# A change to a kernel

A Trainium2 kernel in raw Bass. Each change is traced through the code before it is run; then its result is given, and at the end why.

## The inputs

From the reference program:

~~~python
kernel_name = 'mk_hybrid_d1_jaxref_r8_b96e72'
~~~

The reference program's inputs, by name, type and shape:

~~~text
L0_attn_a_input_data: float32 [16, 256, 128]
L0_attn_a_qk: float32 [128, 128]
L0_attn_a_ov: float32 [128, 128]
L0_attn_b_ln1_g: float32 [128]
L0_attn_b_ln1_b: float32 [128]
L0_attn_b_w_in: float32 [128, 512]
L0_attn_b_w_conv: float32 [256, 4]
L0_attn_b_b_conv: float32 [256]
L0_attn_b_w_xproj: float32 [256, 96]
L0_attn_b_w_dt: float32 [64, 256]
L0_attn_b_b_dt: float32 [256]
L0_attn_b_A_log: float32 [256, 16]
L0_attn_b_Dp: float32 [256]
L0_attn_b_w_out: float32 [256, 128]
L0_attn_b_ln2_g: float32 [128]
L0_attn_b_ln2_b: float32 [128]
L0_attn_b_w_ff1: float32 [128, 512]
L0_attn_b_b_ff1: float32 [512]
L0_attn_b_w_ff2: float32 [512, 128]
L0_attn_b_b_ff2: float32 [128]
L0_ffn_Wg: float32 [128, 8]
L0_ffn_W1: float32 [8, 128, 256]
L0_ffn_W2: float32 [8, 256, 128]
~~~

## The kernel

This version passes the check below. Parts that the changes do not touch are left out, as marked.

~~~python
from contextlib import ExitStack
import concourse.bass as bass
from concourse import mybir
P = 128
ALU = mybir.AluOpType
ACT = mybir.ActivationFunctionType
AX = mybir.AxisListType.X
F32 = mybir.dt.float32
BF16 = mybir.dt.bfloat16
I32 = mybir.dt.int32
EPS = 1e-5
MASKED = -1e30
DIGITS = 15
class Chain:
    def __init__(self, eng, sem):
        self.eng, self.sem = eng, sem
        self.base, self.i, self.per, self.trips, self.k = 0, None, 0, 0, 0
    def loop(self, i, per, trips):
        self.base += self.k
        self.i, self.per, self.trips, self.k = i, per, trips, 0
    def end(self):
        assert self.k == self.per, (self.k, self.per)
        self.base += self.per * self.trips
        self.i, self.k = None, 0
    def step(self, ins):
        ins.then_inc(self.sem, 1)
        self.k += 1
    def wait(self):
        at = self.base + self.k
        self.eng.wait_ge(self.sem, at if self.i is None else self.i * self.per + at)
    def link(self, ins):
        self.step(ins)
        self.wait()
def hybrid_kernel(nc, x_in, qk, ov, ln1_g, ln1_b, w_in, w_conv, b_conv, w_xproj, w_dt, b_dt, A_log, Dp, w_out,
                  ln2_g, ln2_b, w_ff1, b_ff1, w_ff2, b_ff2, Wg, W1, W2, out, normed_rows, routed_out):
    B, S, D = x_in.shape
    T = B * S
    NT = T // P
    E = Wg.shape[1]
# ... lines 40 to 42 left out
    RT = NT + E - 1
    TURNS = -(-NT // 3)
    DI, TAPS = w_conv.shape
    NB = DI // P
# ... lines 47 to 50 left out
    G = 512
    NG = T // G
    GT = G // P
# ... lines 54 to 57 left out
    R8 = 8
    WIDE = 96
    LOW = 6
    assert NT * E == 256 and RT % 6 == 3 and NT % 6 == 2 and FF == 2 * DI and TAPS == GT and S == 2 * P
    with ExitStack() as ctx:
        def sb(name, shape, dt=F32):
            return ctx.enter_context(nc.sbuf_tensor(name, shape, dt))
        def sem(name):
            return ctx.enter_context(nc.semaphore(name))
        bank = [ctx.enter_context(nc.psum_tensor(f"bank{k}", [P, 512], F32)) for k in range(4)]
        decay_ps = ctx.enter_context(nc.psum_tensor("decay_ps", [P, 2, NB, G], F32))
        bank += [decay_ps[:, s, b, :] for s in range(2) for b in range(NB)]
        bank = [b[:, :] for b in bank]
        X = sb("X", [P, NT, D])
        r_delta = sb("r_delta", [P, NB, T])
        r_du = sb("r_du", [P, NB, T])
        r_xm = sb("r_xm", [P, NB, T])
        r_zs = sb("r_zs", [P, NB, T])
        delta, du, xm, zs = r_delta, r_du, r_xm, r_zs
# ... lines 77 to 79 left out
        XN = r_zs[:, 0, :].rearrange("p (j d) -> p j d", j=NT)
        hot_place = r_zs[:, 0, 0:NT * P // 2].bitcast(BF16).rearrange("p (q s r) -> p q s r", q=NT // R8, r=R8)
        hot_tile = r_zs[:, 0, NT * P // 2:(P + NT) * NT // 2].bitcast(BF16).rearrange("p (q k r) -> p q k r",
                                                                                      q=NT // R8, r=R8)
# ... lines 84 to 95 stand in the diff
        bff2_mid = early[0:3, 2368:2368 + D // 2].bitcast(BF16)
        bff2_low = early[0:3, 2432:2432 + D]
        work = sb("work", [P, max(6144, 2048 + B * SP_)])
        def carve(at, *shape):
# ... lines 100 to 103 left out
            v = work[:, at:at + n]
# ... lines 105 to 113 left out
        wg_rows = early[:, 2560:2560 + D * E]
        xsT_t = [carve(4352, G), carve(5504, G)]
        xs = carve(0, 2, GT, P)
# ... lines 117 to 160 left out
        source = sb("source", [P, NT], I32)
# ... lines 162 to 164 left out
        etab = sb("etab", [P, RT // 3], I32)
# ... lines 166 to 169 left out
        base = sb("base", [P, 3])
# ... lines 171 to 179 left out
        gate = sb("gate", [P, NT])
# ... lines 181 to 221 left out
        bff2_parts = sb("bff2_parts", [3, D], BF16)
# ... lines 223 to 226 left out
        s_tables = sem("s_tables")
# ... lines 228 to 248 left out
        s_conv_ps = sem("s_conv_ps")
        class Turn:
            def __init__(self, tag):
# ... lines 252 to 285 stand in the diff
        m_xc_ps = sem("m_xc_ps")
        m_x1_ps = sem("m_x1_ps")
        m_taps = sem("m_taps")
# ... lines 289 to 321 left out
        d_turn = Turn("d")
        d_h_ps = sem("d_h_ps")
        d_h = sem("d_h")
        d_y_ps = sem("d_y_ps")
# ... lines 326 to 333 stand in the diff
            return col(v, 2).broadcast_to([P, E, NT])
        def over_experts(v):
            return col(v, 1).broadcast_to([P, E, NT])
        def by_tile(v):
            return v.rearrange("p e j -> p j e")
        c_rows = routed_out[0:N * T // D, :].rearrange("(n a) d -> n (a d)", n=N)
# ... lines 340 to 342 left out
        def rows(routed, i):
            return routed[bass.ds(i * (3 * P), 3 * P), :].rearrange("(k p) d -> p k d", p=P)
        def slot(i, kind):
            return i % 2 * 2 * GT + kind * GT
        def apart(eng, semaphore, value):
            eng.wait_ge(semaphore, value)
            eng.sem_inc(s_passed, 1)
# ... lines 350 to 360 left out
        BEHIND = 3
# ... lines 362 to 367 left out
        def _(sp):
            for q in range(4):
                a, b = q * NT // 4, (q + 1) * NT // 4
                sp.dma_start(X[:, a:b, :], x_tiles[:, a:b, :]).then_inc(s_x[q], 16)
            sp.dma_start(qk_s[:, :], qk).then_inc(s_attn_w, 16)
            sp.dma_start(ov_s[:, :], ov).then_inc(s_attn_w, 16)
            sp.dma_start(wg_rows, Wg.rearrange("(a d) e -> a (d e)", a=1).broadcast_to([P, D * E])).then_inc(
                s_router, 16)
            def experts(n):
                for e in range(E):
                    sp.dma_start(W1s[:, E - 1 - e, :], W1[e]).then_inc(s_experts[n], 16)
                    sp.dma_start(W2s[:, E - 1 - e], W2[e].rearrange("(c p) d -> p c d", p=P)).then_inc(
                        s_experts[n], 16)
            experts(0)
            def ld(dst, src):
                sp.dma_start(dst, src).then_inc(s_weights, 16)
            with nc.allow_non_contiguous_dma(reason="small weights"):
                sp.wait_ge(s_wide, 1)
                sp.dma_start(Wg_s[:, 0:E], Wg).then_inc(s_router, 16)
# ... lines 387 to 399 left out
                ld(bff2_s, b_ff2.rearrange("(a d) -> a d", a=1).broadcast_to([3, D]))
            def keep_normed(f):
                sp.wait_ge(f.turn.xs, 1)
                sp.dma_start(normed_rows.rearrange("(j p) d -> p j d", p=P), XN).then_inc(f.kept, 16)
            def routed_tiles(f):
                def store(i):
                    sp.wait_ge(f.y, i + 2)
                    sp.dma_start(rows(routed_out, i), ry).then_inc(f.stored, 16)
                sp.sem_inc(f.stored, 16)
                with sp.Fori(0, RT // 3) as i:
                    store(i)
            keep_normed(ffn[0])
            routed_tiles(ffn[0])
            for g in range(NG):
                sp.wait_ge(m_dt, g + 1)
                sp.dma_start(c_rows[:, tokens_of(g)], proj[R + N:PR, g % 2]).then_inc(s_c_rows[g % 2], 16)
            for s in range(2):
                sp.wait_ge(s_c_rows[s], 16 * NG // 2)
            for m in range(STEPS):
                g, n = m // N, m % N
                if m > 2:
                    sp.wait_ge(c_hC, m - 2)
                sp.dma_start(C_bc[m % 3], c_rows[n:n + 1, tokens_of(g)].broadcast_to([P, G])).then_inc(s_C[m % 3], 16)
                if g == NG - 1 and n == Y_TURNS[1] + 4:
                    sp.wait_ge(c_yd, NB * (NG - 1))
                    sp.dma_start(wff1_s, w_ff1).then_inc(s_ff, 16)
# ... lines 426 to 438 stand in the diff
            def slot_tables():
                pool.iota(places, [[1, P], [0, R8]], base=0, channel_multiplier=0,
                          allow_small_or_imprecise_dtypes=True).then_inc(s_tables, 1)
                pool.iota(tiles_k, [[1, NT], [0, R8]], base=0, channel_multiplier=0,
                          allow_small_or_imprecise_dtypes=True).then_inc(s_tables, 1)
# ... lines 444 to 446 left out
            ch.step(pool.affine_select(out=ident[:, :], in_=ident[:, :], compare_op=ALU.not_equal, fill=1.0, base=0,
                                       pattern=[[-1, P]], channel_multiplier=1))
            ch.link(pool.affine_select(out=mask[:, P:S], in_=mask[:, P:S], compare_op=ALU.is_ge, fill=MASKED, base=0,
                                       pattern=[[-1, P]], channel_multiplier=1))
            pool.sem_inc(s_first_const, 1)
# ... lines 452 to 458 left out
            ch.step(pool.iota(em8[:, :, :], [[1, E], [0, NT]], base=-E, channel_multiplier=0,
                              allow_small_or_imprecise_dtypes=True))
            slot_tables()
            ch.step(pool.iota(below[:, :], [[1, 3]], base=-3, channel_multiplier=0,
                              allow_small_or_imprecise_dtypes=True))
            ch.step(pool.iota(tiles_j[:, :], [[1, NT]], base=0, channel_multiplier=0,
                              allow_small_or_imprecise_dtypes=True))
            ch.step(pool.iota(rows_p[:, :], [[0, 1]], base=0, channel_multiplier=1,
                              allow_small_or_imprecise_dtypes=True))
            ch.step(pool.memset(same_expert[:, :], 1.0))
            ch.step(pool.iota(digits[:, :], [[1, 3]], base=1, channel_multiplier=0))
            ch.link(pool.iota(kk[:, :, :], [[1, RT], [-1, E]], base=-1, channel_multiplier=0,
                              allow_small_or_imprecise_dtypes=True))
            ch.step(pool.iota(kk[:, :, E - 1], [[-1, RT]], base=RT - 1, channel_multiplier=0,
                              allow_small_or_imprecise_dtypes=True))
            ch.step(pool.affine_select(out=not_before_b[:, :], in_=not_before_b[:, :], compare_op=ALU.is_ge,
                                       fill=0.0, base=0, pattern=[[-1, P]], channel_multiplier=1))
# ... lines 476 to 478 left out
            ch.step(pool.affine_select(out=blocks, in_=blocks, compare_op=ALU.is_ge, fill=0.0, base=0,
                                       pattern=[[-pairs, P // pairs], [0, pairs]], channel_multiplier=1))
            ch.wait()
            ch.step(pool.affine_select(out=blocks, in_=blocks, compare_op=ALU.is_ge, fill=0.0, base=pairs - 1,
                                       pattern=[[pairs, P // pairs], [0, pairs]], channel_multiplier=-1))
            ch.wait()
            pool.sem_inc(s_const, 1)
            pool.wait_ge(s_router, 32)
            half = D * E // 2
            while half >= E:
                ch.link(pool.tensor_tensor(wg_rows[:, 0:half], wg_rows[:, 0:half], wg_rows[:, half:2 * half], ALU.add))
                half //= 2
# ... lines 491 to 498 stand in the diff
                    for s in range(min(3, NT - i * 3)):
                        k = i * 3 + s
# ... lines 501 to 512 stand in the diff
            pool.wait_ge(m_relu, NG)
            pool.wait_ge(m_soft, NG)
            pool.tensor_tensor(delta[:, :, last_soft], pos_part[parts], ln_part[parts], ALU.add).then_inc(m_delta, 1)
# ... lines 516 to 519 left out
            for m in range(STEPS):
                pool.wait_ge(c_h, m + 1)
                pool.wait_ge(s_C[m % 3], 16 * (m // 3 + 1))
                pool.tensor_tensor(h[:, m % 4], h[:, m % 4], col(C_bc[m % 3]).broadcast_to([P, NB, G]),
                                   ALU.mult).then_inc(c_hC, 1)
            pool.wait_ge(c_dBu, STEPS)
            ch.link(pool.memset(resets[:, :, :], 1.0))
            ch.link(pool.memset(resets[:, :, 0:1], 0.0))
# ... lines 528 to 533 stand in the diff
            ch = Chain(act, a_chain)
            A = nc.scalar.activation
            act.preload_act_table(ACT.Exp)
# ... lines 537 to 560 left out
            def tokens_turned(g):
                act.wait_ge(ffn[0].turn.ps, g + 1)
                A(xsT_t[g % 2], bank[TOKEN_BANK[g % 2]], ACT.Copy).then_inc(ffn[0].turn.xT, 1)
            def kept_logits(g):
                f = ffn[0]
# ... lines 566 to 576 left out
            attend(B)
            for g in range(3, NG):
                tokens_turned(g)
# ... lines 580 to 591 stand in the diff
                    for s in range(3):
                        act.wait_ge(f.h_ps, i * 3 + (s + 1))
                        A(rhT[:, s], bank[s][:, 0:F], ACT.Gelu).then_inc(f.h, 1)
                with act.Fori(0, RT // 3) as i:
                    tiles(i)
            route_ffn(ffn[0])
# ... lines 598 to 611 left out
            def mixer_rows(g):
# ... lines 613 to 615 left out
                for q in range(GT):
                    j = g * GT + q
                    last = A(xs[:, g % 2, q, :], X[:, j, :], ACT.Identity, scale=rs2[:, j:j + 1],
                             bias=nmr2[:, j:j + 1])
                last.then_inc(m_turn.xs, 1)
# ... lines 621 to 624 left out
            for g in range(NG):
                at = slice(g * G, (g + 1) * G)
                if g < UNFOLDED:
                    turned_group(g + 1)
                    act.wait_ge(m_xc_ps, g + 1)
                    A(xm[:, 0, at], bank[2], ACT.Silu, bias=bconv_s[:, 0:1]).then_inc(m_xc, 1)
# ... lines 631 to 634 left out
                if g >= UNFOLDED:
                    act.wait_ge(m_xc_ps, g + 1)
                    A(xm[:, 0, at], bank[X0_BANK[g]], ACT.Copy, scale=wconv_s[:, 0, PAD:TAPS]).then_inc(m_taps, 1)
# ... lines 638 to 655 left out
            def softened(g):
                s = g % 2
                act.wait_ge(m_abs, g + 1)
                ch.wait()
# ... lines 660 to 727 left out
            def mixed_rows(g):
                act.wait_ge(d_factors, g + 1)
                for q in range(GT):
                    at = slot(g, 0) + q
                    last = A(xs_d[:, q, :], XA[:, g * GT + q, :], ACT.Identity, scale=rs2[:, at:at + 1],
                             bias=nmr2[:, at:at + 1])
                last.then_inc(d_turn.xs, 1)
            def mixed_turned(g):
                act.wait_ge(d_turn.ps, g + 1)
                A(xsT_d, bank[5], ACT.Identity, scale=g2[:, 0:1], bias=b2[:, 0:1]).then_inc(d_turn.xT, 1)
# ... lines 738 to 744 left out
            def kept(g):
# ... lines 746 to 767 left out
        def _(dve):
# ... lines 769 to 802 left out
            ch.wait()
            norm_factors(slice(0, NT // 4), NT // 4)
            dve.wait_ge(s_first_const, 1)
            def attend(n, c=0):
# ... lines 807 to 823 left out
                if has(-1):
# ... lines 825 to 834 left out
                    apart(dve, a_fin, n + (c + 2))
# ... lines 836 to 841 left out
            ch.wait()
            norm_factors(slice(NT // 4, NT), NT * 3 // 4)
            with dve.Fori(0, ATT_LOOP) as i:
                ch.loop(i, 2 * 4, ATT_LOOP)
                for c in range(2):
                    attend(i * 2, FIRST + c)
            ch.end()
            for n in range(FIRST + 2 * ATT_LOOP, B + 1):
                attend(n)
            ch.wait()
            norm_factors(slice(0, NT), NT)
            dve.wait_ge(s_const, 1)
            def route_ffn(f, n):
                logits = logits_s
                dve.wait_ge(f.logits_s, NG)
# ... lines 857 to 863 stand in the diff
                ch.step(V.tensor_scalar(cand[:, :], digits[:, :], 2 * (DIGITS - 1), None, ALU.logical_shift_left))
                ch.step(V.tensor_scalar(low[:, :], digits[:, :], LOW - 2, None, ALU.logical_shift_left))
                dve.wait_ge(f.turned, 1)
                ch.link(V.tensor_copy(probT, bank[4][:, 0:2 * P].rearrange("p (h t) -> p h t", h=2)))
                def three(v):
                    return v.broadcast_to([P, 3])
                for k in range(DIGITS):
                    shift = 2 * (DIGITS - 1 - k)
                    unit, finer = float(1 << shift), shift - 2
                    with nc.allow_low_precision(reason="counts up to 256 are exact"):
                        for c in range(3):
                            last = V.tensor_scalar(reached[:, c], probT, cand[:, c:c + 1].bitcast(F32), 0.0,
                                                   ALU.is_ge, ALU.add, accum_out=n_reached[:, c:c + 1])
                        last.then_inc(f.flags, 1)
                    top = cand if shift >= LOW else low
                    if shift > 0 and shift != LOW:
                        ch.step(V.scalar_tensor_tensor(out=base[:, :], in0=below[:, :], scalar=float(1 << finer),
                                                       in1=three(top[:, 0:1]), op0=ALU.mult, op1=ALU.add))
# ... lines 882 to 884 left out
                    ch.link(V.tensor_scalar(enough[:, :], bank[3][:, 0:3], CAP - 0.5, 0.0, ALU.is_ge, ALU.add,
                                            accum_out=digit[:, :]))
                    if shift > LOW:
                        ch.link(V.scalar_tensor_tensor(out=cand[:, :], in0=three(digit[:, :]), scalar=unit,
                                                       in1=base[:, :], op0=ALU.mult, op1=ALU.add))
                    else:
# ... lines 891 to 893 left out
                        elif shift > 0:
                            ch.link(V.scalar_tensor_tensor(out=low[:, :], in0=three(digit[:, :]), scalar=unit,
# ... lines 896 to 900 left out
                V.tensor_tensor(thr_row.bitcast(I32), low[:, 0:1].broadcast_to([P, P]),
                                high[:, :].broadcast_to([P, P]), ALU.bitwise_or).then_inc(f.to_turn, 1)
# ... lines 903 to 907 left out
                with nc.allow_low_precision(reason="counts up to 32 are exact"):
                    V.tensor_reduce(cnt_b[:, :], above, AX, ALU.add).then_inc(f.flags, 1)
# ... lines 910 to 919 left out
                ch.link(V.scalar_tensor_tensor(out=first, in0=fC, scalar=float(CAP), in1=equal, op0=ALU.is_lt,
                                               op1=ALU.mult))
                ch.link(V.tensor_tensor(sel, first, above, ALU.add))
                with nc.allow_low_precision(reason="whole numbers"):
                    ch.link(V.tensor_reduce(tl_b, by_tile(sel), AX, ALU.max))
                ch.link(V.tensor_tensor(sel, sel, over_experts(tl_b), ALU.subtract))
                ch.link(V.scalar_tensor_tensor(out=fA, in0=sel, scalar=2.0, in1=prob, op0=ALU.mult, op1=ALU.add))
                ch.link(V.tensor_reduce(gate[:, :], by_tile(fA), AX, ALU.max))
                ch.link(V.tensor_tensor(fB, fA, over_experts(gate[:, :]), ALU.is_equal))
                ch.link(V.tensor_tensor(fB, fB, em8[:, :, :], ALU.mult))
                with nc.allow_low_precision(reason="whole numbers"):
                    ch.link(V.tensor_reduce(tl_b, by_tile(fB), AX, ALU.min))
# ... lines 932 to 940 left out
                with nc.allow_low_precision(reason="whole numbers"):
                    V.tensor_reduce(pos[:, :], by_tile(fC), AX, ALU.add).then_inc(f.routed, 1)
                dve.wait_ge(f.routed, 1)
                ch.step(V.tensor_scalar(tile_no, pos[:, :], P.bit_length() - 1, None, ALU.logical_shift_right))
# ... lines 945 to 951 stand in the diff
                    return col(v.rearrange("p (q r) -> p q r", r=R8), 2).broadcast_to([P, *eights])
# ... lines 953 to 959 stand in the diff
                                    col(place_b[:, q * R8:(q + 1) * R8], 1).broadcast_to([P, P, R8]),
                                    ALU.is_equal).then_inc(f.hot_place, 1)
                ch.step(V.tensor_scalar(pair_at, tl_b, float(E), float(P), ALU.add, ALU.mult))
# ... lines 963 to 965 left out
                ch.link(V.tensor_tensor(kcmp[:, :, :], col(e8i[:, 0:E - 1]).broadcast_to([P, RT, E - 1]),
                                        kk[:, :, 0:E - 1], ALU.is_gt))
                ch.link(V.tensor_reduce(ktab[:, :], kcmp[:, :, :], AX, ALU.add))
                ch.link(V.tensor_tensor(ktab[:, :], ktab[:, :], kk[:, :, E - 1], ALU.min))
                three = ktab[:, :].rearrange("p (i s) -> p i s", s=3)
                ch.link(V.scalar_tensor_tensor(out=three[:, :, 1], in0=three[:, :, 2], scalar=float(E),
                                               in1=three[:, :, 1], op0=ALU.mult, op1=ALU.add))
# ... lines 973 to 981 stand in the diff
                    if not first:
                        dve.wait_ge(f.h_ps, i * 3)
                    for s in range(3):
                        last = V.tensor_copy(W1x[:, s:s + 1], W1s[:, bass.ds(behind[s], 1), :])
                    if turned:
                        dve.wait_ge(f.x_ps, i + 1)
                        last = V.tensor_copy(sorted_xT[:, bass.ds(i * 3 + E - 1, turned), :],
                                             bank[6][:, 0:turned * P].rearrange("p (s t) -> p s t", s=turned))
                    last.then_inc(f.x, 1)
# ... lines 991 to 1009 stand in the diff
                ch.wait()
            route_ffn(ffn[0], 0)
            dve.wait_ge(s_weights, 16 * (N_WEIGHTS - 1))
            dve.wait_ge(s_conv_ps, 1)
            V.tensor_tensor(wfold[:, :, 0:P], col(win_s[:, 0:P]).broadcast_to([P, TAPS, P]),
# ... lines 1015 to 1019 left out
            dve.sem_inc(s_prepared, 1)
            ch.link(V.tensor_copy(bff2_hi, bff2_s))
            ch.step(V.tensor_scalar(bff2_parts[:, :], bff2_hi, ident[0:3, 0:1], None, ALU.mult))
            ch.link(V.tensor_tensor(bff2_rest, bff2_s, bff2_hi, ALU.subtract))
# ... lines 1024 to 1026 left out
            ch.link(V.tensor_tensor(bff2_low, bff2_rest, bff2_mid, ALU.subtract))
            V.scalar_tensor_tensor(out=bff2_parts[:, :], in0=bff2_low, scalar=ident[0:3, 2:3],
                                   in1=bff2_parts[:, :], op0=ALU.mult, op1=ALU.add).then_inc(s_prepared, 1)
            def joined(g):
                gathered_group(ffn[0], g)
                for j in range(g * GT, (g + 1) * GT):
                    ch.step(tile_stats(X, j))
                ch.wait()
            def factors(g, n):
                norm_factors(slice(g * GT, (g + n) * GT), n * GT, slice(0, 2))
                dve.sem_inc(m_factors, n)
# ... lines 1038 to 1084 left out
            def soft(g):
                at = tokens_of(g)
                dve.wait_ge(m_relu, g + 1)
                dve.wait_ge(m_soft, g + 1)
                V.tensor_tensor(delta[:, :, at], pos_part[g % 2], ln_part[g % 2], ALU.add).then_inc(m_delta, 1)
                dve.wait_ge(m_delta, g + 1)
                V.tensor_tensor(du[:, :, at], delta[:, :, at], xm[:, :, at], ALU.mult).then_inc(m_du, 1)
# ... lines 1092 to 1137 left out
            def mixed(g):
# ... lines 1139 to 1150 left out
                ch.wait()
                for q in range(GT):
                    ch.step(V.bn_stats(stats[:, slot(g, 0) + q, :], XA[:, g * GT + q, :]))
            def factors_of(i):
                a = slot(i, 0 if i < NG else 1)
                b = slot(i, 1 if i >= BEHIND else 0) + GT
                if 1 < i < NG + 2:
                    dve.wait_ge(d_turn.xs, i - 1)
                ch.wait()
                norm_factors(slice(a, b), b - a, slice(1, 2))
                dve.sem_inc(d_factors, 1)
                if i >= BEHIND:
                    at, tiles = slot(i, 1), slice((i - BEHIND) * GT, (i - BEHIND + 1) * GT)
                    ch.step(V.tensor_copy(rs[:, tiles], rs2[:, at:at + GT]))
                    ch.step(V.tensor_copy(nmr[:, tiles], nmr2[:, at:at + GT]))
            def finished(g):
# ... lines 1167 to 1172 left out
                last.then_inc(d_x, 1)
                dve.wait_ge(d_x, g + 1)
# ... lines 1175 to 1184 left out
            for g in range(1, NG + 1):
                finished(g - 1)
                if g + 2 < NG:
                    mixed(g + 2)
# ... lines 1189 to 1197 stand in the diff
            pe_.wait_ge(s_first_const, 1)
            pe_.wait_ge(s_attn_w, 32)
            pe_.sem_inc(a_fin, 2)
# ... lines 1201 to 1206 left out
            def weighted(n, c=0):
# ... lines 1208 to 1211 left out
                mm(bank[6 + r][:, 0:P], pT_a[:, r, 0:P], v[0], start=True, stop=True)
                mm(bank[6 + r][:, P:S], pT_a[:, r, P:2 * P], v[0], start=True, stop=False)
                mm(bank[6 + r][:, P:S], pT_a[:, r, 2 * P:3 * P], v[1], start=False, stop=True).then_inc(a_out_ps, 1)
            def attend(n, c=0):
# ... lines 1216 to 1226 left out
                if has(0):
                    pe_.wait_ge(a_uv, n + (c + 1))
                    mm(bank[4 + s][:, 0:P], uv_a[:, s, 0:P], xT_a[:, s, 0:P], start=True, stop=True)
# ... lines 1230 to 1282 left out
            def route_ffn(f, n):
                pe_.wait_ge(f.to_turn, 1)
# ... lines 1285 to 1288 left out
                for k in range(DIGITS):
                    pe_.wait_ge(f.flags, k + 1)
                    mm(bank[3][:, 0:3], same_expert[:, :], n_reached[:, :], start=True, stop=True).then_inc(
                        f.counts, 1)
                pe_.wait_ge(f.to_turn, 2)
# ... lines 1294 to 1296 left out
                mm(bank[1][:, 0:E * NT], ones_b[:, :], flags, start=True, stop=True)
                mm(bank[0][:, 0:E * NT], not_before_b[:, :], flags, start=True, stop=False).then_inc(f.counts, 1)
                pe_.wait_ge(f.flags, DIGITS + 2)
                mm(bank[0][:, 0:E * NT], ones_b[:, :], over_tiles(cnt_b[:, :]), start=False, stop=True).then_inc(
                    f.counts, 1)
                pe_.wait_ge(f.flags, DIGITS + 3)
                mm(bank[1][:, 0:E * NT], ones_b[:, :], flags, start=True, stop=True)
                mm(bank[0][:, 0:E * NT], not_before_b[:, :], flags, start=True, stop=True).then_inc(f.counts, 1)
                pe_.wait_ge(f.tile_ids, 2)
                for j in range(NT):
                    q, r = j // R8, j % R8
                    if r == 0:
                        pe_.wait_ge(f.hot_place, q + 1)
# ... lines 1310 to 1315 stand in the diff
                def turned_tiles(m, u, turned=3):
                    pe_.wait_ge(f.loaded[u], m * 48 + 16 * turned)
                    for s in range(turned):
                        last = tr(bank[6][:, s * P:(s + 1) * P], xin[:, u, s, :], ident[:, :])
                    last.then_inc(f.x_ps, 1)
                def tiles(m, u, turned=3):
                    i = m * 2 + u
                    three = pe_.value_load(etab[0:1, bass.ds(i, 1)], min_val=0, max_val=E ** 3 - 1)
                    behind = [three % E, three // E % E, three // (E * E)]
                    pe_.wait_ge(f.x, i + 1)
                    for s in range(3):
                        rows_of = sorted_xT[:, bass.ds(i * 3 + s + behind[s], 1), :].rearrange("p a t -> p (a t)")
                        for c in range(FC):
                            last = mm(bank[s][:, c * P:(c + 1) * P], W1x[:, s, c * P:(c + 1) * P], rows_of,
# ... lines 1330 to 1334 left out
                    for s in range(3):
                        pe_.wait_ge(f.h, i * 3 + (s + 1))
                        for c in range(FC):
                            last = mm(bank[7][:, s * P:(s + 1) * P], rhT[:, s, c * P:(c + 1) * P],
                                      W2s[:, bass.ds(behind[s], 1), c, :].rearrange("p a d -> p (a d)"),
                                      start=(c == 0), stop=(c == FC - 1))
                    last.then_inc(f.y_ps, 1)
# ... lines 1342 to 1345 left out
                for i in range(NT // 6 * 2 - 2, RT // 3):
                    tiles(i // 2, i % 2, min(3, max(0, NT - (i + 1) * 3)))
                pe_.wait_ge(f.y, RT // 3 + 1)
# ... lines 1349 to 1354 left out
            def turned_group(turn, g):
                pe_.wait_ge(turn.xs, g + 1)
# ... lines 1357 to 1361 left out
            pe_.sem_inc(m_xc, 1)
            pe_.sem_inc(m_z, 1)
# ... lines 1364 to 1401 left out
            pe_.sem_inc(m_raw, 2)
# ... lines 1403 to 1449 left out
            def summed(m):
# ... lines 1451 to 1454 left out
                for k in range(GT):
                    for b in range(NB):
                        at = k % 2 * DI + b * P
# ... lines 1458 to 1472 left out
            def out_proj(g):
# ... lines 1474 to 1478 left out
                if g > 3:
                    pe_.wait_ge(ffn[1].turn.xT, g - 3)
# ... lines 1481 to 1513 left out
            def mixed_turned(g):
                pe_.wait_ge(d_turn.xs, g + 1)
                for q in range(GT):
                    last = tr(bank[5][:, q * P:(q + 1) * P], xs_d[:, q, :], ident[:, :])
                last.then_inc(d_turn.ps, 1)
            def hidden(g):
                pe_.wait_ge(d_turn.xT, g + 1)
# ... lines 1521 to 1523 left out
            def dense_out(g):
                pe_.wait_ge(d_x, g)
# ... lines 1526 to 1534 left out
            def tokens_turned(g):
                pe_.wait_ge(d_x, g + 1)
                pe_.wait_ge(p_xa, min(g + 4, NG))
                if g > 0:
                    pe_.wait_ge(ffn[1].turn.xT, g)
                for q in range(GT):
                    last = tr(bank[OUT_BANK][:, q * P:(q + 1) * P], X[:, g * GT + q, :], ident[:, :])
                last.then_inc(ffn[1].turn.ps, 1)
            def logits(g):
                pe_.wait_ge(ffn[1].turn.xT, g + 1)
                if g > 0:
                    pe_.wait_ge(ffn[1].logits_s, g)
# ... lines 1547 to 1549 left out
                last.then_inc(ffn[1].logits, 1)
# ... lines 1551 to 1599 left out
~~~

## The check

Each version is built for the chip and then run in the instruction-level simulator with its race detector on. The run must end, and the outputs must be finite and agree with the reference within bounds. A version can fail by a data race, a semaphore race, a deadlock, NaN or inf, wrong values, a read of memory that it has not written, or a refusal by the build. The simulator fills memory that was never written with NaN and refuses most reads of bytes that still belong to an earlier tile.

## Change 1, to the kernel above

~~~diff
--- before.py
+++ after.py
@@ -84,12 +84,25 @@
         tile_ids = r_zs[:, 0, (P + NT) * NT // 2:(P + 3 * NT) * NT // 2].bitcast(BF16).rearrange(
             "p (c q k r) -> p c q k r", c=2, q=NT // R8, r=R8)
         Y = r_zs[:, 1, :].rearrange("p (j d) -> p j d", j=NT)
+        gate_hot = r_zs[:, 1, 0:3 * NT * NT // 2].bitcast(BF16).rearrange("p (c q k r) -> p c q k r", c=3,
+                                                                          q=NT // R8, r=R8)
+        padded_y = r_delta[:, :, :].rearrange("p b t -> p (b t)")[:, 0:(RT + E - 1) * P].rearrange(
+            "p (k d) -> p k d", d=D)
+        sorted_y = padded_y[:, E - 1:E - 1 + NT, :]
         XA = r_delta[:, 0, :].rearrange("p (j d) -> p j d", j=NT)
         early = r_delta[:, 1, :]
         mask, qk_s, ov_s = early[:, 0:S], early[:, S:S + D], early[:, S + D:S + 2 * D]
         wconv_row = early[0:1, 512:512 + TAPS * DI].rearrange("p (k c) -> p k c", k=TAPS)
         kcmp = early[:, 1536:1536 + RT * (E - 1)].rearrange("p (k e) -> p k e", e=E - 1)
         ktab = early[:, 1856:1856 + RT]
+        bound = early[:, 2496:2496 + RT * (E - 1)].rearrange("p (k e) -> p k e", e=E - 1)
+        lowest, highest, slot_no, inside = (early[:, 2784 + k * RT:2784 + (k + 1) * RT] for k in range(4))
+        gate_part = early[:, 2944:2944 + 3 * NT // 2].bitcast(BF16).rearrange("p (c j) -> p c j", c=3)
+        gate_rest = early[:, 2992:2992 + NT]
+        gate_slot = early[:, 3024:3024 + NT]
+        padded_gate = early[:, 3024 - (E - 1):3024 + RT]
+        gate_pair = early[:, 3072:3072 + 3]
+        first_slot = early[:, 3080:3080 + RT]
         bff2_s = early[0:3, 2048:2048 + D]
         bff2_hi = early[0:3, 2176:2176 + D // 2].bitcast(BF16)
         bff2_rest = early[0:3, 2240:2240 + D]
@@ -252,34 +265,37 @@
                 self.xs = sem(f"{tag}_xs")
                 self.ps = sem(f"{tag}_ps")
                 self.xT = sem(f"{tag}_xT")
+        gathered = [sem(f"f_gathered{g}") for g in range(NG)]
+        shifted, exps, kept = sem("f_shifted"), sem("f_exps"), sem("f_kept")
+        hot_tile_made, source_ps, source_made = sem("f_hot_tile"), sem("f_source_ps"), sem("f_source")
         class Ffn:
             def __init__(self, l):
+                self.n = l + 1
                 self.turn = Turn(f"f{l}")
                 self.logits = sem(f"f{l}_logits")
                 self.logits_s = sem(f"f{l}_logits_s")
-                self.shifted = sem(f"f{l}_shifted")
-                self.exps = sem(f"f{l}_exps")
+                self.shifted = shifted
+                self.exps = exps
                 self.to_turn = sem(f"f{l}_to_turn")
                 self.turned = sem(f"f{l}_turned")
                 self.flags = sem(f"f{l}_flags")
                 self.counts = sem(f"f{l}_counts")
                 self.routed = sem(f"f{l}_routed")
-                self.kept = sem(f"f{l}_kept")
-                self.hot_tile = sem(f"f{l}_hot_tile")
+                self.kept = kept
+                self.hot_tile = hot_tile_made
                 self.tile_ids = sem(f"f{l}_tile_ids")
                 self.hot_place = sem(f"f{l}_hot_place")
-                self.source_ps = sem(f"f{l}_source_ps")
-                self.source = sem(f"f{l}_source")
+                self.source_ps = source_ps
+                self.source = source_made
                 self.loaded = [sem(f"f{l}_loaded{u}") for u in range(2)]
                 self.x_ps = sem(f"f{l}_x_ps")
                 self.x = sem(f"f{l}_x")
                 self.h_ps = sem(f"f{l}_h_ps")
                 self.h = sem(f"f{l}_h")
                 self.y_ps = sem(f"f{l}_y_ps")
+                self.gate_ps = sem(f"f{l}_gate_ps")
                 self.y = sem(f"f{l}_y")
                 self.stored = sem(f"f{l}_stored")
-                self.gathered = [sem(f"f{l}_gathered{g}") for g in range(NG)]
-                self.added = sem(f"f{l}_added")
         ffn = [Ffn(0), Ffn(1)]
         m_turn = Turn("m")
         m_factors = sem("m_factors")
@@ -326,8 +342,10 @@
         d_factors = sem("d_factors")
         d_x = sem("d_x")
         s_out = sem("s_out")
+        s_added = sem("s_added")
         x_tiles = x_in.rearrange("b (h p) d -> p (b h) d", p=P)
         out_tiles = out.rearrange("b (h p) d -> p (b h) d", p=P)
+        out_rows = out.rearrange("b s d -> (b s) d")
         def col(v, axis=1):
             return v.unsqueeze(axis)
         def over_tiles(v):
@@ -426,13 +444,12 @@
                     sp.dma_start(wff2_s, w_ff2.rearrange("(c p) d -> p c d", p=P)).then_inc(s_ff, 16)
             sp.wait_ge(c_uT_ps, NG * GT)
             experts(1)
-            keep_normed(ffn[1])
-            routed_tiles(ffn[1])
             for g in range(NG):
                 a, b = g * GT, (g + 1) * GT
-                sp.wait_ge(ffn[1].added, g + 1)
+                sp.wait_ge(d_x, g + 1)
                 sp.dma_start(out_tiles[:, a:b, :], X[:, a:b, :]).then_inc(s_out, 16)
-            sp.wait_ge(s_out, 16 * NG)
+            keep_normed(ffn[1])
+            sp.wait_ge(s_added, 16 * NT)
         @block.gpsimd
         def _(pool):
             ch = Chain(pool, g_chain)
@@ -491,8 +508,8 @@
             ch.link(pool.tensor_scalar(wg_rows[:, 0:E], wg_rows[:, 0:E], -1.0 / D, None, ALU.mult))
             pool.tensor_tensor(Wg_s[:, 0:E], Wg_s[:, 0:E], wg_rows[:, 0:E], ALU.add).then_inc(s_wide, 1)
             def routed(f):
-                pool.wait_ge(f.source, 1)
-                pool.wait_ge(f.kept, 16)
+                pool.wait_ge(f.source, f.n)
+                pool.wait_ge(f.kept, 16 * f.n)
                 for i in range(TURNS):
                     if i > 1:
                         pool.wait_ge(f.x_ps, i - 1)
@@ -501,12 +518,21 @@
                         pool.indirect_dma_start(out=xin[:, i % 2, s, :], out_offset=None, in_=normed_rows,
                                                 in_offset=bass.IndirectOffsetOnAxis(ap=source[:, k:k + 1],
                                                                                     axis=0)).then_inc(f.loaded[i % 2], 16)
+                if f.n == 2:
+                    pool.wait_ge(s_out, 16 * NG)
+                    for k in range(NT):
+                        pool.wait_ge(f.y, min(k + E - 1, RT - 1) // 3 + 2)
+                        pool.indirect_dma_start(out=out_rows,
+                                                out_offset=bass.IndirectOffsetOnAxis(ap=source[:, k:k + 1], axis=0),
+                                                in_=sorted_y[:, k, :], in_offset=None,
+                                                compute_op=ALU.add).then_inc(s_added, 16)
+                    return
                 pool.wait_ge(f.stored, 16 * (RT // 3 + 1))
                 for j in range(NT):
                     pool.indirect_dma_start(out=Y[:, j, :], out_offset=None, in_=routed_out,
                                             in_offset=bass.IndirectOffsetOnAxis(ap=pos[:, j:j + 1],
                                                                                 axis=0)).then_inc(
-                                                f.gathered[j // GT], 16)
+                                                gathered[j // GT], 16)
             routed(ffn[0])
             last_soft, parts = tokens_of(NG - 1), (NG - 1) % 2
             pool.wait_ge(m_delta, NG - 1)
@@ -528,6 +554,10 @@
             pool.sem_inc(s_const, 1)
             pool.wait_ge(d_x, 1)
             slot_tables()
+            pool.iota(first_slot, [[P, RT]], base=-P * (E - 1), channel_multiplier=1,
+                      allow_small_or_imprecise_dtypes=True).then_inc(s_tables, 1)
+            pool.wait_ge(d_turn.xs, NG)
+            pool.memset(sorted_y, 0.0).then_inc(s_tables, 1)
             routed(ffn[1])
         @block.scalar
         def _(act):
@@ -580,12 +610,12 @@
                 kept_logits(g - 1)
             kept_logits(NG - 1)
             def route_ffn(f):
-                act.wait_ge(f.shifted, 1)
+                act.wait_ge(f.shifted, f.n)
                 A(pe, pe, ACT.Exp).then_inc(f.exps, 1)
                 for j in range(NT):
                     last = A(XN[:, j, :], X[:, j, :], ACT.Identity, scale=rs[:, j:j + 1], bias=nmr[:, j:j + 1])
                 last.then_inc(f.turn.xs, 1)
-                act.wait_ge(f.hot_tile, 1)
+                act.wait_ge(f.hot_tile, f.n)
                 A(tile_ids[:, 0], hot_tile, ACT.Copy, scale=rows_p[:, 0:1]).then_inc(f.tile_ids, 1)
                 act.preload_act_table(ACT.Gelu)
                 def tiles(i):
@@ -857,7 +887,7 @@
                 ch.link(V.tensor_reduce(tl, by_tile(logits), AX, ALU.max))
                 ch.link(V.tensor_tensor(pe, logits, over_experts(tl), ALU.subtract))
                 V.tensor_tensor(pe, pe, over_experts(rs), ALU.mult).then_inc(f.shifted, 1)
-                dve.wait_ge(f.exps, 1)
+                dve.wait_ge(f.exps, f.n)
                 ch.link(V.tensor_reduce(tl, by_tile(pe), AX, ALU.add))
                 ch.link(V.reciprocal(tl, tl))
                 V.tensor_tensor(prob, pe, over_experts(tl), ALU.mult).then_inc(f.to_turn, 1)
@@ -945,7 +975,7 @@
                 ch.link(V.tensor_scalar(place, pos[:, :], P - 1, None, ALU.bitwise_and))
                 ch.step(V.tensor_copy(tile_b, tile_no))
                 ch.link(V.tensor_copy(place_b, place))
-                dve.wait_ge(f.kept, 16)
+                dve.wait_ge(f.kept, 16 * f.n)
                 dve.wait_ge(s_tables, 2 * n + 2)
                 eights = (NT // R8, NT, R8)
                 def each(v):
@@ -953,7 +983,7 @@
                 hot = V.tensor_tensor(hot_tile, col(tiles_k, 1).broadcast_to([P, *eights]), each(tile_b),
                                       ALU.is_equal)
                 hot.then_inc(f.hot_tile, 1)
-                dve.wait_ge(f.hot_tile, 1)
+                dve.wait_ge(f.hot_tile, f.n)
                 V.tensor_tensor(tile_ids[:, 1], hot_tile, each(tiles_j[:, :]), ALU.mult).then_inc(f.tile_ids, 1)
                 for q in range(NT // R8):
                     V.tensor_tensor(hot_place[:, q], places,
@@ -973,9 +1003,38 @@
                 V.scalar_tensor_tensor(out=etab[:, :], in0=three[:, :, 1], scalar=float(E), in1=three[:, :, 0],
                                        op0=ALU.mult, op1=ALU.add).then_inc(f.routed, 1)
                 dve.wait_ge(f.routed, 2)
-                dve.wait_ge(f.source_ps, 1)
+                if n == 1:
+                    ch.link(V.tensor_copy(gate_part[:, 0], gate[:, :]))
+                    ch.link(V.tensor_tensor(gate_rest, gate[:, :], gate_part[:, 0], ALU.subtract))
+                    ch.link(V.tensor_copy(gate_part[:, 1], gate_rest))
+                    ch.link(V.tensor_tensor(gate_part[:, 2], gate_rest, gate_part[:, 1], ALU.subtract))
+                    for c in range(3):
+                        last = V.tensor_tensor(gate_hot[:, c], hot_tile, each(gate_part[:, c]), ALU.mult)
+                    last.then_inc(f.to_turn, 1)
+                dve.wait_ge(f.source_ps, f.n)
                 ch.link(V.tensor_scalar(ktab[:, 0:NT], bank[2][:, NT:2 * NT], float(P), None, ALU.mult))
                 V.tensor_tensor(source[:, :], ktab[:, 0:NT], bank[2][:, 0:NT], ALU.add).then_inc(f.source, 1)
+                if n == 1:
+                    reached_now = kcmp[:, :, :]
+                    begin = col(starts[:, 1:E]).broadcast_to([P, RT, E - 1])
+                    ch.link(V.scalar_tensor_tensor(out=bound, in0=reached_now, scalar=0.5, in1=begin, op0=ALU.is_lt,
+                                                   op1=ALU.mult))
+                    ch.link(V.tensor_reduce(lowest, bound, AX, ALU.max))
+                    ch.link(V.scalar_tensor_tensor(out=bound, in0=reached_now, scalar=-2.0 * T, in1=begin,
+                                                   op0=ALU.mult, op1=ALU.add))
+                    ch.link(V.tensor_reduce(highest, bound, AX, ALU.min))
+                    ch.step(V.tensor_scalar(highest, highest, -float(T), 2.0 * T, ALU.min, ALU.add))
+                    dve.wait_ge(s_tables, 6)
+                    ch.link(V.tensor_reduce(slot_no, reached_now, AX, ALU.add))
+                    ch.link(V.scalar_tensor_tensor(out=slot_no, in0=slot_no, scalar=float(P), in1=first_slot,
+                                                   op0=ALU.mult, op1=ALU.add))
+                    ch.step(V.tensor_tensor(inside, slot_no, lowest, ALU.is_ge))
+                    ch.link(V.tensor_tensor(highest, slot_no, highest, ALU.is_lt))
+                    ch.link(V.tensor_tensor(inside, inside, highest, ALU.mult))
+                    dve.wait_ge(f.gate_ps, 1)
+                    ch.link(V.tensor_copy(gate_slot, bank[1][:, 0:NT]))
+                    for c in range(1, 3):
+                        ch.link(V.tensor_tensor(gate_slot, gate_slot, bank[1][:, c * NT:(c + 1) * NT], ALU.add))
                 def turned_tiles(i, first=False, turned=3):
                     three = dve.value_load(etab[0:1, bass.ds(i, 1)], min_val=0, max_val=E ** 3 - 1)
                     behind = [three % E, three // E % E, three // (E * E)]
@@ -991,19 +1050,46 @@
                 def tiles(i, turned=None):
                     if turned is not None:
                         turned_tiles(i + 1, turned=turned)
+                    if n == 1:
+                        three = dve.value_load(etab[0:1, bass.ds(i, 1)], min_val=0, max_val=E ** 3 - 1)
+                        behind = [three % E, three // E % E, three // (E * E)]
+                        for s in range(3):
+                            last = V.tensor_tensor(gate_pair[:, s:s + 1], inside_at(i * 3 + s),
+                                                   gate_at(i * 3 + s + behind[s]), ALU.mult)
+                            ch.step(last)
+                        ch.wait()
+                        apart(dve, f.y_ps, i + 1)
+                        for s in range(3):
+                            row = y_at(i * 3 + s + behind[s])
+                            last = V.scalar_tensor_tensor(out=row, in0=bank[7][:, s * P:(s + 1) * P],
+                                                          scalar=gate_pair[:, s:s + 1], in1=row, op0=ALU.mult,
+                                                          op1=ALU.add)
+                            ch.link(last)
+                        dve.sem_inc(f.y, 1)
+                        return
                     dve.wait_ge(f.stored, i * 16 + 16)
                     dve.wait_ge(f.y_ps, i + 1)
                     V.tensor_copy(ry, bank[7][:, 0:3 * P].rearrange("p (s d) -> p s d", s=3)).then_inc(f.y, 1)
+                def y_at(at):
+                    return padded_y[:, bass.ds(at, 1), :].rearrange("p a d -> p (a d)")
+                def inside_at(at):
+                    return inside[:, bass.ds(at, 1)]
+                def gate_at(at):
+                    return padded_gate[:, bass.ds(at, 1)]
                 dve.wait_ge(s_experts[n], 16 * 2 * E)
                 turned_tiles(0, True)
                 with dve.Fori(0, TURNS - 2) as i:
+                    if n == 1:
+                        ch.loop(i, 6, TURNS - 2)
                     tiles(i, 3)
+                if n == 1:
+                    ch.end()
                 tiles(TURNS - 2, NT % 3)
                 for i in range(TURNS - 1, RT // 3 - 1):
                     tiles(i, 0)
                 tiles(RT // 3 - 1)
             def gathered_group(f, g):
-                dve.wait_ge(f.gathered[g], 16 * GT)
+                dve.wait_ge(gathered[g], 16 * GT * f.n)
                 for j in range(g * GT, (g + 1) * GT):
                     ch.step(V.scalar_tensor_tensor(out=X[:, j, :], in0=Y[:, j, :], scalar=gate[:, j:j + 1],
                                                    in1=X[:, j, :], op0=ALU.mult, op1=ALU.add))
@@ -1189,9 +1275,6 @@
                 factors_of(g + 2)
             ch.wait()
             route_ffn(ffn[1], 1)
-            for g in range(NG):
-                gathered_group(ffn[1], g)
-                dve.sem_inc(ffn[1].added, 1)
         @block.tensor
         def _(pe_):
             mm, tr = nc.tensor.matmul, nc.tensor.transpose
@@ -1310,6 +1393,13 @@
                     last = mm(bank[2][:, 0:2 * NT], hot_place[:, q, :, r], tile_ids[:, :, q, :, r],
                               start=(j == 0), stop=(j == NT - 1))
                 last.then_inc(f.source_ps, 1)
+                if n == 1:
+                    pe_.wait_ge(f.to_turn, 3)
+                    for j in range(NT):
+                        q, r = j // R8, j % R8
+                        last = mm(bank[1][:, 0:3 * NT], hot_place[:, q, :, r], gate_hot[:, :, q, :, r],
+                                  start=(j == 0), stop=(j == NT - 1))
+                    last.then_inc(f.gate_ps, 1)
                 pe_.wait_ge(f.routed, 2)
                 pe_.wait_ge(s_experts[n], 16 * 2 * E)
                 pe_.sem_inc(f.y, 1)
~~~

### Trace

**Step 1. Hunks in order.**
- Views: `gate_hot` in `r_zs[:, 1]`; `padded_y`/`sorted_y` over flat `r_delta`; `bound`, `lowest`…`first_slot` in `early`.
- Semaphores: `gathered`, `shifted`, `exps`, `kept`, `hot_tile`, `source_ps`, `source` become shared, with thresholds scaled by `f.n`. `gate_ps` and `s_added` are new; `added` goes.
- `out_rows` is a row view of `out`.
- SP: `out` is stored from `X` after `d_x`, then `keep_normed(ffn[1])`; the last wait is on `s_added`.
- Pool: layer 2 scatters with add into `out_rows`; `first_slot` iota and `sorted_y` memset.
- Act: `f.n` thresholds.
- DVE: gate parts, slot masks, gated accumulation into `padded_y`; the final gather and add is removed.
- PE: gate matmul into `bank[1]`.

**Step 2. Sizes.** The asserts fit NT = 32, E = 8, RT = 39, TURNS = 11, RT//3 = 13. With eight banks in all NB = 2, and with D = 128, T = 4096.
- `padded_y` has 46*128 = 5888 elements, running to `early` 1792. `sorted_y` is flat 896..4992, so `early` 0..896.
- `kcmp` is `early` 1536..1809, `ktab` 1856..1895, `bound` 2496..2769, the four RT vectors 2784..2940, `gate_part` 2944..2992, `gate_rest` ..3024, `gate_slot` 3024..3056, `gate_pair` 3072..3075, `first_slot` 3080..3119.
- `padded_y` overlaps `kcmp` in its padded tail only. Does any write reach index 39 or more?

**Step 3. Row indices.** `kk` is k-e-1, and `ktab` counts `e8i > kk`, then takes the minimum with RT-1-k, so k+behind ≤ 38. At k = 0 all seven `kk` are negative, giving behind 7 for non-negative `e8i`; k = 1 gives at least 6. The index stays in 7..38, inside `sorted_y`. The static bound of the last trip is 36+2+7 = 45, which fits 46 in both `padded_y` and `padded_gate` (3017..3063). `inside` is indexed by k ≤ 38. The unwritten padding is not read. The lines that form `e8i` and `starts` are left out.

**Step 4. Masks.** `kcmp` = 1 means a boundary is not yet passed. `lowest` is the largest passed start. `highest` is the smallest unpassed start less 2T; `min(-T)` then `+2T` gives that start, or T when none is left. `slot_no` is P*(k-e)+p from the unclamped sum. A clamped slot has k-e > 31, so `slot_no` ≥ T and `inside` is 0; its visit adds zero to row 38. The unlinked `highest` step is covered, since the following `ch.link` waits for the whole chain count.

**Step 5. Gate matmul.** `gate_hot[:, c]` is [P,4,32,8], matching `each(...)`. Three bf16 parts carry the fp32 gate. `to_turn` gets 1 from `prob`, 2 from `thr_row`, 3 from the last gate product, and PE waits for 3. The rhs [P,3,32] gives 96 columns in `bank[1]`, one group with `start` at j = 0. Could expert matmuls overwrite `bank[1]` before `gate_slot` is read? PE `tiles` wait on `f.x`, raised by DVE only after the linked reads of `bank[1]`. Each of those adds has one PSUM input, as the Trainium skill requires for VectorE.

**Step 6. Shared semaphores.** Can layer 2 satisfy a layer 1 wait? Layer 2 increments `shifted` only after DVE has left layer 1, whose own wait on `exps` needed Act to pass `shifted`. `source` 1 is taken by Pool before its gathers, which `joined` needs. `kept` 32 comes from SP after `ffn[1].turn.xs`. Only layer 1 uses `gathered`, so the threshold is 64. No crossing is found.

**Step 7. DVE loop.** Each trip has three `ch.step` and three `ch.link`: six, equal to `ch.loop(i, 6, TURNS - 2)`. `turned_tiles` takes none. Trips 0 to 8 run inside, then i = 9, 10, 11, 12 outside. In trip 0, `apart` waits `y_ps` 1. The linked adds finish, then `dve.sem_inc(f.y, 1)` makes 2, with PE's initial 1. Trip 4 leaves 6; trip 12 leaves 14, equal to PE's `f.y, RT // 3 + 1`. Since the adds are linked, `bank[7]` is free when `f.y` rises. `gate_pair` is rewritten only after its readers end. The adds take one PSUM input, one SBUF input and a [P,1] fp32 scalar: legal.

**Step 8. Scatter.** Row k of `sorted_y` is index k+7, whose last contributor is slot min(k+7, 38). The wait is that slot's turn + 2: k = 0 gives 4 (turns 0 to 2), k = 16 gives 9 (turns 0 to 7), k = 31 gives 14. The clamped zero adds hit only index 38, covered by 14.
The Trainium skill says duplicate rows in one scatter lose additions, and an accumulate beside another write of the same bytes loses one. `source` maps each slot to its token, so rows are distinct within and between the DMAs. The plain stores are closed by `pool.wait_ge(s_out, 16 * NG)`. Accumulation is issued from GpSimd, as the skill demands. All 32 increments are awaited at 16*NT.

**Step 9. Progress.** SP stores need `d_x`, raised by DVE before routing; then `keep_normed` needs Act's `XN`. Pool completes the tables before waiting on `source`, while DVE needs `s_tables` 4 and then 6: 2 + 2 + iota + memset = 6. Nothing waits in a circle. The removed `stored` waits go with the removed DRAM round trip, and DVE returns before its own `f.stored` wait.

**Step 10. Memset.** `sorted_y` covers `XA` tiles 7..31. Pool waits `d_turn.xs` NG, raised after Act's `mixed_rows` reads the last group of `XA`. The `bn_stats` reads come before that group's `d_factors`, hence earlier. At g = 5 DVE issues `mixed(7)` and `factors_of(7)`, so the wait can be met while `finished(5)` to `finished(7)` are still to run. Do those, or `dense_out`, read `XA` as the residual? Their lines are left out. If they do, the memset races with them; every printed reader of `XA` is ordered.
`first_slot` lies in delta's second block. Pool has already passed `c_h` STEPS, so the scan has consumed delta.

**Step 11. Weighing.** Index ranges, counts, banks and the accumulating DMA all close. The riskiest new access is the memset over `XA`, closed for its printed readers by `pool.wait_ge(d_turn.xs, NG)`. An omitted later reader would turn this into a data race, the main doubt. On the printed lines the forecast is a pass, with moderate confidence.

Verdict before the run: it passes the check (chance of passing: 57 in 100).

### Result

The version passed the check. It also gave the right result on a Trainium2 chip.

## Why change 1 passed

A near version failed with a semaphore race:

~~~text
SemaphoreRace: DVE (I-5806) increments semaphore 178:f1_tile_ids from 2 to 3 and is not ordered after PE (I-11107)'s wait for it >= 2, which can be met by Activation (I-2918) (incremented it to 2) and also by this update: on hardware the wait may pass after either.
~~~

From that version to this one:

~~~diff
--- before.py
+++ after.py
@@ -343,4 +343,5 @@
         d_x = sem("d_x")
         s_out = sem("s_out")
+        s_added = sem("s_added")
         x_tiles = x_in.rearrange("b (h p) d -> p (b h) d", p=P)
         out_tiles = out.rearrange("b (h p) d -> p (b h) d", p=P)
@@ -449,5 +450,5 @@
                 sp.dma_start(out_tiles[:, a:b, :], X[:, a:b, :]).then_inc(s_out, 16)
             keep_normed(ffn[1])
-            sp.wait_ge(s_out, 16 * (NG + NT))
+            sp.wait_ge(s_added, 16 * NT)
         @block.gpsimd
         def _(pool):
@@ -525,5 +526,5 @@
                                                 out_offset=bass.IndirectOffsetOnAxis(ap=source[:, k:k + 1], axis=0),
                                                 in_=sorted_y[:, k, :], in_offset=None,
-                                                compute_op=ALU.add).then_inc(s_out, 16)
+                                                compute_op=ALU.add).then_inc(s_added, 16)
                     return
                 pool.wait_ge(f.stored, 16 * (RT // 3 + 1))
@@ -1010,5 +1011,5 @@
                     for c in range(3):
                         last = V.tensor_tensor(gate_hot[:, c], hot_tile, each(gate_part[:, c]), ALU.mult)
-                    last.then_inc(f.tile_ids, 1)
+                    last.then_inc(f.to_turn, 1)
                 dve.wait_ge(f.source_ps, f.n)
                 ch.link(V.tensor_scalar(ktab[:, 0:NT], bank[2][:, NT:2 * NT], float(P), None, ALU.mult))
@@ -1394,5 +1395,5 @@
                 last.then_inc(f.source_ps, 1)
                 if n == 1:
-                    pe_.wait_ge(f.tile_ids, 3)
+                    pe_.wait_ge(f.to_turn, 3)
                     for j in range(NT):
                         q, r = j // R8, j % R8
~~~

The most breakable place is the signal that `gate_hot` is ready. `f.tile_ids` has two producers: Act for `tile_ids[:, 0]` and DVE for `tile_ids[:, 1]`, and PE waits for 2. The near version put the `gate_hot` increment there too. Nothing printed makes DVE wait for Act between its two increments, so DVE alone could bring the count to 2. PE would then start the `bank[2]` matmuls before Act wrote `tile_ids[:, 0]`. The message says this: Activation (I-2918) raised it to 2 in that run, yet DVE (I-5806) could also meet PE's wait (I-11107).

This version uses `last.then_inc(f.to_turn, 1)` and `pe_.wait_ge(f.to_turn, 3)`. All printed increments of `to_turn` are DVE's: `prob`, `thr_row`, `gate_hot`. PE waits for 1, 2 and 3 in turn, and DVE's later routing needs PE's counts, though those DVE waits are left out. So `f.tile_ids` is back to one increment per producer.

The deciding rule lies behind the message: a later increment that can also meet a wait must be ordered after that wait or after the increments that the wait counted. The chip run was right as well. The near version on a chip is not run.

The trace in hindsight. Step 5 decided the critical place: "`to_turn` gets 1 from `prob`, 2 from `thr_row`, 3 from the last gate product". It never asked whether a third increment could meet an earlier wait, nor said that one producer is why it cannot, so the real risk was only partly closed. Recounted and right: seven to 38 for the row index, 6 chain steps per trip, `f.y` ending at 14, `s_tables` at 6. Step 10's open doubt, a late reader of `XA` beside the memset, rested on left-out lines; the clean race-detector run raises no such race. Step 3 left `e8i` and `starts` unseen; the values agreed.

To carry over. When a change adds an increment to a semaphore that two engines already raise, check whether one engine's increments alone can meet an existing wait before the other engine has done its work.
